# A change to a kernel

A Trainium2 kernel in raw Bass. Each change is traced through the code before it is run; then its result is given, and at the end why.

## The inputs

The reference program's inputs, by name, type and shape:

~~~text
x: float32 [8, 128, 256]
ctx_2048: float32 [8, 128, 256]
mask_BxS2_bk0: bool [8, 128]
L0_attn_Wq: float32 [256, 256]
L0_attn_bq: float32 [256]
L0_attn_Wk: float32 [256, 64]
L0_attn_bk: float32 [64]
L0_attn_Wv: float32 [256, 64]
L0_attn_bv: float32 [64]
L0_attn_Wo: float32 [64, 256]
L0_attn_bo: float32 [256]
L0_ffn_w_gate_up: float32 [1408, 256]
L0_ffn_w_down: float32 [256, 704]
~~~

## The kernel

This version passes the check below. Parts that the changes do not touch are left out, as marked.

~~~python
from contextlib import ExitStack
import numpy as np
import concourse.bass as bass
from concourse import mybir
F32 = mybir.dt.float32
F32R = mybir.dt.float32r
BF16 = mybir.dt.bfloat16
I16 = mybir.dt.int16
U8 = mybir.dt.uint8
ALU = mybir.AluOpType
ACT = mybir.ActivationFunctionType
AX = mybir.AxisListType
N_Q, N_KV = 16, 4
LN_EPS = 1e-5
QMAX = 127.0
Q_EPS = 1e-8
MASKED = -1e30
ATTENTION = (0, 1, 2, 3, 4)
FFN = (0, 1, 2, 3, 4, 5)
def rope_table(tokens, d):
    inv_freq = (1.0 / np.float32(10000.0) ** (np.arange(d // 2, dtype=np.float32) * np.float32(2.0) / np.float32(d)))
    emb = np.arange(tokens, dtype=np.float32)[:, None] * inv_freq.astype(np.float32)[None, :]
    cos, sin = np.cos(emb), np.sin(emb)
    return np.concatenate([cos, cos, -sin, sin], axis=1).astype(np.float32)
def decoder_layer(nc, x, ctx_in, mask, Wq, bq, Wk, bk, Wv, bv, Wo, bo, w_gu, w_down, rope, out):
    B, T, D = x.shape
    P = 128
    G = N_Q // N_KV
    H = N_KV
    DH = D // N_Q
    CKV = H * DH
    DC = D // P
    FF = w_down.shape[1]
    WT = 2 * FF // P
    FH = FF // 2
    FC = -(-FF // P)
    FL = FF - (FC - 1) * P
    QKV = 3 * CKV
    W1_FIRST = 4
    SELF_SCALE = 1.0 / float(np.sqrt(np.float32(DH)))
    CROSS_SCALE = 1.0 / float(np.sqrt(np.float32(D)))
    assert T == P and B % 2 == 0 and 2 * FF % P == 0 and FH <= 512 and WT == B + 3
    with ExitStack() as stack:
        def sb(name, shape, dt=F32):
            return stack.enter_context(nc.sbuf_tensor(name, shape, dt))
        ident = sb("ident", [P, P])
        ident_b = sb("ident_b", [P, P], BF16)
        causal = sb("causal", [P, H, T], BF16)
        ones = sb("ones", [P, P])
        ones_b = sb("ones_b", [3, P], BF16)
        exp_first = sb("exp_first", [1, 1])
        big_row = sb("big_row", [1, P], BF16)
        pow_exp = sb("pow_exp", [P, B])
        rope_sb = sb("rope_sb", [P, 4 * (DH // 2)])
        wq_raw = sb("wq_raw", [P, DC, D])
        wk_raw = sb("wk_raw", [P, DC, CKV])
        wqkv = sb("wqkv", [P, DC, QKV])
# ... lines 58 to 83 left out
        ln1_mv = sb("ln1_mv", [P, B, 2])
        ln1_var = sb("ln1_var", [P, B])
        ln1_negmean = sb("ln1_negmean", [P, B])
        ln1_affine = sb("ln1_affine", [P, B, 2])
        ln1_now = [sb(f"ln1_now{i}", [P, 2]) for i in range(2)]
        xn1 = [sb(f"xn1_{i}", [P, D]) for i in range(2)]
        xn1_T = sb("xn1_T", [P, DC, T])
        rot_cos = sb("rot_cos", [P, 2 * CKV])
        rot_sin = sb("rot_sin", [P, 2 * CKV])
        qk_rot = sb("qk_rot", [P, 2 * CKV])
        v_ones = [sb(f"v_ones{i}", [P, H, DH + 1]) for i in range(2)]
        head_block = sb("head_block", [CKV, H, T])
        qk_T = [sb(f"qk_T{i}", [CKV, 2, T]) for i in range(2)]
        k_block = [sb(f"k_block{i}", [CKV, H, T]) for i in range(2)]
        s_negmax = sb("s_negmax", [P, H])
        s_shifted = sb("s_shifted", [P, H, T])
        p_self = [sb(f"p_self{i}", [P, H, T]) for i in range(2)]
        p_self_T = sb("p_self_T", [P, H, T])
        y_rsum = sb("y_rsum", [P, H])
        y_aug = sb("y_aug", [P, CKV + 1])
        y_T = sb("y_T", [CKV + 1, T])
        x1_sum = sb("x1_sum", [P, 1])
        x1_negmean = [sb(f"x1_negmean{i}", [P, 1]) for i in range(2)]
# ... lines 107 to 139 left out
        h_amax = sb("h_amax", [P, 1])
        h_max_scaled = sb("h_max_scaled", [P, 1])
        h_scale = [sb(f"h_scale{i}", [P, 1]) for i in range(2)]
        h_scale_d = [sb(f"h_scale_d{i}", [P, 1]) for i in range(2)]
        h_inv = sb("h_inv", [P, 1])
        h_factor = [sb(f"h_factor{i}", [P, 1]) for i in range(2)]
        h_int = sb("h_int", [P, FF], I16)
        h_T = sb("h_T", [P, FC, T], BF16)
        ffn = [sb(f"ffn{i}", [P, D]) for i in range(2)]
        bank = [stack.enter_context(nc.psum_tensor(f"bank{i}", [P, 512], F32)) for i in range(8)]
        ps_lnw = bank[0]
        ps_qkv = bank[1]
        ps_c = bank[2]
        ps_s = bank[3]
        ps_p = bank[4]
        ps_y = bank[5]
        ps_xc = bank[6]
        ps_r = bank[7]
        YT0, YO0 = P, 2 * P
        ps_w2 = [bank[1], bank[3]]
        ps_w2_row = bank[4]
        ps_x = bank[0]
        ps_gate = [bank[1], bank[3]]
        ps_up = [bank[4], bank[5]]
        ps_h = bank[6]
        ps_d = bank[2]
        names = """waits_passed ident_zero ident_ready ident_b_ready causal_zero causal_ready const_ready pow_exp_ready
            wqkv_q wqkv_ready bias_q b_parts_ready excluded_ready any_valid_ready valid_psum valid_ready
            ln1_stats_done ln1_mv_done ln1_var_ready ln1_rstd_done ln1_ready exp_loaded b_step ln1_now_ready zeros_ready
            xn1_ready xn1_transposed xn1_T_ready qkv_done rot_cos_done rot_sin_done qk_ready v_ready
            qk_transposed qk_T_ready k_block_ready head_rows head_block_ready
            scores_done negmax_done shifted_ready p_ready p_transposed p_T_ready y_done y_rsum_done y_ready
            y_transposed y_T_ready attn_done x1_ready
            x1_negmean_done x1_sumsq_done ln2_var_done ln2_rstd_ready c_scale_ready xc_ready xc_transposed xc_T_ready
            cross_scores_done cross_negmax_done cross_bias_ready cross_p_ready cross_p_transposed cross_p_T_ready
            readout_done cross_rsum_done cross_factor_done x2_ready
            w1_amax_done w1_scale_done w1_inv_ready w1_int_ready w1_q_ready w1_transposed w1_hi_ready w1_lo_ready
            w2_amax_done w2_scale_done w2_inv_ready w2_int_ready w2_diag_ready w2_transposed w2_evacuated w2_T_ready
            w2_row_done w2_row_ready
            ln3_stats_done ln3_mv_done ln3_var_ready ln3_rstd_ready xn3_ready x_amax_done x_scale_done x_scale_h_ready x_inv_ready
            x_int_ready x_transposed x_T_ready gate_done up_done gate_ready up_ready hid_ready
# ... lines 181 to 183 left out
        s = {n: stack.enter_context(nc.semaphore(n)) for n in names}
        x_in_loaded = [stack.enter_context(nc.semaphore(f"x_in_loaded{i}")) for i in range(2)]
        ctx_loaded = [stack.enter_context(nc.semaphore(f"ctx_loaded{i}")) for i in range(2)]
        out_stored = [stack.enter_context(nc.semaphore(f"out_stored{i}")) for i in range(2)]
        def done(eng, name, j):
            eng.wait_ge(s[name], j + 1)
        def free(eng, name, j, back=1):
            if type(j) is int and j < back:
                return
            eng.wait_ge(s[name], j + 1 - back)
        def passed(eng):
            eng.sem_inc(s["waits_passed"], 1)
        def at(half, u, back):
            q = (u - back) // 2
            return 2 * half + (u - back), (u - back) % 2, half + q
        block = stack.enter_context(nc.Block())
        @block.sync
        def _(sp):
            def load_x(j, par):
                sp.dma_start(x_in[par][:, :], x[j]).then_inc(x_in_loaded[par], 16)
            def load_ctx(j, par):
                sp.dma_start(ctx_sb[par][:, :], ctx_in[j]).then_inc(ctx_loaded[par], 16)
            load_x(0, 0)
            sp.dma_start(b_raw[:, 0:D], bq.unsqueeze(0).to_broadcast([3, D])).then_inc(s["bias_loaded"], 16)
            sp.dma_start(b_raw[:, D:D + CKV], bk.unsqueeze(0).to_broadcast([3, CKV])).then_inc(s["bias_loaded"], 16)
            sp.dma_start(b_raw[:, D + CKV:D + 2 * CKV], bv.unsqueeze(0).to_broadcast([3, CKV])).then_inc(s["bias_loaded"], 16)
            sp.dma_start(wq_raw[:, :, :], Wq.rearrange("(c p) n -> p c n", p=P)).then_inc(s["wqkv_loaded"], 16)
            sp.dma_start(wk_raw[:, :, :], Wk.rearrange("(c p) n -> p c n", p=P)).then_inc(s["wqkv_loaded"], 16)
# ... lines 212 to 216 left out
            sp.dma_start(resid[:, :, :], x.rearrange("b t d -> t b d")).then_inc(s["resid_loaded"], 16)
            sp.dma_start(mask_row[:, :], mask.rearrange("b t -> (b t)").unsqueeze(0)).then_inc(s["mask_loaded"], 16)
            sp.dma_start(wo_aug[0:CKV, :], Wo).then_inc(s["wo_loaded"], 16)
            sp.dma_start(wo_aug[CKV:CKV + 1, :], bo.unsqueeze(0)).then_inc(s["wo_loaded"], 16)
            sp.dma_start(w1_raw[:, W1_FIRST:WT, :], w1_tiles[:, W1_FIRST:WT, :]).then_inc(s["w1_loaded"], 16)
            load_ctx(0, 0)
# ... lines 223 to 247 left out
        def _(pe):
            def transpose_xn1(half, u):
                k, par, n = at(half, u, 0)
                free(pe, "w1_lo_ready", 2 * k if type(k) is int and k < 3 else k + 3)
                done(pe, "xn1_ready", k)
                for c in range(DC):
                    last = nc.tensor.transpose(ps_lnw[:, c * T:(c + 1) * T], xn1[par][:, c * P:(c + 1) * P], ident[:, :])
                last.then_inc(s["xn1_transposed"], 1)
# ... lines 256 to 266 left out
                for c in range(DC):
                    last = nc.tensor.matmul(ps_qkv[:, 0:QKV], xn1_T[:, c, :], wqkv[:, c, :],
                                            start=False, stop=c == DC - 1)
                last.then_inc(s["qkv_done"], 1)
            def transpose_qk(half, u):
                k, _, _ = at(half, u, 0)
                done(pe, "qk_ready", k)
                passed(pe)
                for i in range(2):
                    last = nc.tensor.transpose(ps_qkv[0:CKV, D + i * T:D + (i + 1) * T],
                                               qk_rot[:, i * CKV:(i + 1) * CKV], ident[:, :])
                last.then_inc(s["qk_transposed"], 1)
            def self_scores(half, u):
                j, par, _ = at(half, u, 0)
                nc.tensor.matmul(ps_s[:, :], ident_b[:, :], causal[:, :, :], start=True, stop=False)
                done(pe, "k_block_ready", j)
                nc.tensor.matmul(ps_s[:, :], qk_T[par][:, 0, :], k_block[par][:, :, :],
                                 start=False, stop=True).then_inc(s["scores_done"], 1)
            def transpose_p(half, u):
                j, par, _ = at(half, u, 1)
                done(pe, "p_ready", j)
                for h in range(H):
                    last = nc.tensor.transpose(ps_p[:, h * T:(h + 1) * T], p_self[par][:, h, :], ident[:, :])
                last.then_inc(s["p_transposed"], 1)
            def weigh_values(half, u):
                j, par, _ = at(half, u, 1)
                done(pe, "p_T_ready", j)
                free(pe, "x1_ready", j)
                for h in range(H):
                    last = nc.tensor.matmul(ps_y[:, h * (DH + 1):(h + 1) * (DH + 1)], p_self_T[:, h, :],
                                            v_ones[par][:, h, :], start=True, stop=True)
                last.then_inc(s["y_done"], 1)
            def transpose_y(half, u):
                j, _, _ = at(half, u, 2)
                done(pe, "y_ready", j)
                nc.tensor.transpose(ps_y[0:CKV + 1, YT0:YT0 + T], y_aug[:, :], ident[:, :]).then_inc(s["y_transposed"], 1)
            def project_out(half, u):
                j, _, _ = at(half, u, 2)
                done(pe, "y_T_ready", j)
                nc.tensor.matmul(ps_y[:, YO0:YO0 + D], y_T[:, :], wo_aug[:, :],
                                 start=True, stop=True).then_inc(s["attn_done"], 1)
            def transpose_xc(half, u):
                j, par, n = at(half, u, 3)
                done(pe, "xc_ready", j)
                pe.wait_ge(ctx_loaded[par], 16 * (n + 1))
                for c in range(DC):
                    nc.tensor.transpose(ps_xc[:, c * T:(c + 1) * T], xc[par][:, c * P:(c + 1) * P], ident[:, :])
                for c in range(DC):
                    last = nc.tensor.transpose(ps_xc[:, D + c * T:D + (c + 1) * T],
                                               ctx_sb[par][:, c * P:(c + 1) * P], ident[:, :])
                last.then_inc(s["xc_transposed"], 1)
            def cross_scores(half, u):
                j, _, _ = at(half, u, 3)
                done(pe, "xc_T_ready", j)
                nc.tensor.matmul(ps_c[:, 0:T], big_row[0:1, :], excluded[0:1, bass.ds(j * T, T)], start=True, stop=False)
                for c in range(DC):
                    last = nc.tensor.matmul(ps_c[:, 0:T], xc_T[:, c, :], xc_T[:, DC + c, :],
                                            start=False, stop=c == DC - 1)
                last.then_inc(s["cross_scores_done"], 1)
            def transpose_cross_p(half, u):
                j, par, _ = at(half, u, 4)
                done(pe, "cross_p_ready", j)
                nc.tensor.transpose(ps_r[:, 0:T], p_cross[par][:, :], ident[:, :]).then_inc(s["cross_p_transposed"], 1)
            def readout(half, u):
                j, par, _ = at(half, u, 4)
                done(pe, "cross_p_T_ready", j)
                nc.tensor.matmul(ps_r[:, D:2 * D], p_cross_T[:, :], ctx_sb[par][:, :],
                                 start=True, stop=True).then_inc(s["readout_done"], 1)
            def attention_slot(half, u, stages=ATTENTION, tiles=()):
                if 2 in stages:
                    transpose_y(half, u)
                if 4 in stages:
                    transpose_cross_p(half, u)
                if 0 in stages:
                    transpose_xn1(half, u)
                if 2 in stages:
                    project_out(half, u)
                if 0 in stages:
                    project(half, u)
                if 3 in stages:
                    transpose_xc(half, u)
                if 1 in stages:
                    transpose_p(half, u)
                for o, par in tiles:
                    transpose_w1(o, par)
                if 0 in stages:
                    transpose_qk(half, u)
                if 4 in stages:
                    readout(half, u)
                if 3 in stages:
                    cross_scores(half, u)
                if 1 in stages:
                    weigh_values(half, u)
                if 0 in stages:
                    self_scores(half, u)
            def ps16(ps):
                return ps[:, :].bitcast(BF16)
# ... lines 364 to 367 left out
            pe.wait_ge(s["ident_b_ready"], 1)
            pe.wait_ge(s["causal_ready"], 1)
            attention_slot(0, 0, (0,), [(0, 0), (1, 1)])
            attention_slot(0, 1, (0, 1), [(2, 0), (3, 1)])
            pe.wait_ge(s["wo_loaded"], 32)
            attention_slot(1, 0, (0, 1, 2), [(4, 0), (5, 1)])
            pe.wait_ge(s["any_valid_ready"], 1)
            nc.tensor.matmul(ps_r[:, 0:B], ones[0:1, :], any_valid[0:1, :], start=True, stop=True).then_inc(s["valid_psum"], 1)
            pe.wait_ge(s["excluded_ready"], 1)
            attention_slot(1, 1, (0, 1, 2, 3), [(6, 0)])
# ... lines 378 to 391 left out
            nc.tensor.matmul(ps_w2_row[:, 0:D], ones[:, :], w2_diag[:, :, :],
                             start=True, stop=True).then_inc(s["w2_row_done"], 1)
            def transpose_x(half, u):
                k, par, _ = at(half, u, 0)
# ... lines 396 to 461 left out
        def _(act):
            def evacuate_xn1(half, u):
                k, _, _ = at(half, u, 0)
                done(act, "xn1_transposed", k)
                nc.scalar.copy(xn1_T[:, :, :], ps_lnw[:, 0:D].rearrange("p (c t) -> p c t", c=DC)).then_inc(s["xn1_T_ready"], 1)
            def upper_w1(o):
                done(act, "w1_transposed", o)
                nc.scalar.copy(w1_hi[:, :, bass.ds(o * P, P)],
                               ps_lnw[:, D:2 * D].rearrange("p (c t) -> p c t", c=DC)).then_inc(s["w1_hi_ready"], 1)
            def evacuate_qk(half, u):
                k, par, _ = at(half, u, 0)
                done(act, "qk_transposed", k)
                nc.scalar.copy(qk_T[par][:, :, :], ps_qkv[0:CKV, D:2 * D].rearrange("p (i t) -> p i t", i=2)).then_inc(s["qk_T_ready"], 1)
            def exp_self(half, u):
                j, par, _ = at(half, u, 1)
                done(act, "shifted_ready", j)
                nc.scalar.activation(p_self[par][:, :, :], s_shifted[:, :, :], ACT.Exp, scale=SELF_SCALE).then_inc(s["p_ready"], 1)
            def evacuate_p(half, u):
                j, _, _ = at(half, u, 1)
                done(act, "p_transposed", j)
                nc.scalar.copy(p_self_T[:, :, :], ps_p[:, :].rearrange("p (h t) -> p h t", h=H)).then_inc(s["p_T_ready"], 1)
            def evacuate_y(half, u):
                j, _, _ = at(half, u, 2)
                done(act, "y_transposed", j)
                nc.scalar.copy(y_T[:, :], ps_y[0:CKV + 1, YT0:YT0 + T]).then_inc(s["y_T_ready"], 1)
            def centre(half, u):
                j, par, _ = at(half, u, 2)
                done(act, "x1_negmean_done", j)
                nc.scalar.activation(xc[par][:, :], resid[:, j, :], ACT.Identity, bias=x1_negmean[par][:, 0:1]).then_inc(s["xc_ready"], 1)
            def square(half, u):
                j, par, _ = at(half, u, 2)
                nc.scalar.activation(x1_square[:, :], resid[:, j, :], ACT.Square, bias=x1_negmean[par][:, 0:1],
                                     accum_out=x1_sumsq[par][:, 0:1]).then_inc(s["x1_sumsq_done"], 1)
            def evacuate_xc(half, u):
                j, _, _ = at(half, u, 3)
                done(act, "xc_transposed", j)
                nc.scalar.copy(xc_T[:, :, :], ps_xc[:, :].rearrange("p (c t) -> p c t", c=2 * DC)).then_inc(s["xc_T_ready"], 1)
            def exp_cross(half, u):
                j, par, _ = at(half, u, 3)
                done(act, "cross_bias_ready", j)
                nc.scalar.activation(p_cross[par][:, :], ps_c[:, 0:T], ACT.Exp, bias=c_bias[:, 0:1], scale=c_scale[par][:, 0:1],
                                     accum_out=c_sum[par][:, 0:1]).then_inc(s["cross_p_ready"], 1)
            def evacuate_cross_p(half, u):
                j, _, _ = at(half, u, 4)
                done(act, "cross_p_transposed", j)
                nc.scalar.copy(p_cross_T[:, :], ps_r[:, 0:T]).then_inc(s["cross_p_T_ready"], 1)
            def quantise_w1(o, par):
                done(act, "w1_inv_ready", o)
                free(act, "w1_q_ready", o, 2)
                nc.scalar.mul(w1_int[par][:, :], w1_raw[:, o, :], w1_inv[par][:, 0:1]).then_inc(s["w1_int_ready"], 1)
            def attention_slot(half, u, stages=ATTENTION, tiles=()):
                if 2 in stages:
                    evacuate_y(half, u)
                if 4 in stages:
                    evacuate_cross_p(half, u)
                if 0 in stages:
                    evacuate_xn1(half, u)
                for o, par in tiles:
                    quantise_w1(o, par)
                if 1 in stages:
                    exp_self(half, u)
                if 3 in stages:
                    evacuate_xc(half, u)
                for o, par in tiles:
                    upper_w1(o)
                if 0 in stages:
                    evacuate_qk(half, u)
                if 1 in stages:
                    evacuate_p(half, u)
                if 2 in stages:
                    centre(half, u)
                    square(half, u)
                if 3 in stages:
                    exp_cross(half, u)
# ... lines 536 to 549 left out
            def quantise_h(half, u):
                j, par, _ = at(half, u, 3)
                free(act, "h_transposed", j)
                done(act, "h_factor_ready", j)
                nc.scalar.mul(h_int[:, :], hid[par][:, :], h_factor[par][:, 0:1]).then_inc(s["h_int_ready"], 1)
            def evacuate_x(half, u):
                j, _, _ = at(half, u, 1)
                free(act, "up_done", j)
                done(act, "x_transposed", j)
                nc.scalar.copy(x_int_T[:, :, :], ps_x[:, 0:D // 2].bitcast(I16).rearrange("p (c t) -> p c t", c=DC)).then_inc(s["x_T_ready"], 1)
            def silu_gate(half, u):
                j, par, _ = at(half, u, 1)
                done(act, "gate_done", j)
                for i in range(2):
                    last = nc.scalar.activation(gate[par][:, i, :], ps_gate[i][:, 0:FH], ACT.Silu, scale=x_scale[par][:, 0:1])
                last.then_inc(s["gate_ready"], 1)
            def evacuate_up(half, u):
                j, par, _ = at(half, u, 1)
                done(act, "up_done", j)
                for i in range(2):
                    last = nc.scalar.copy(up[par][:, i, :], ps_up[i][:, 0:FH])
                last.then_inc(s["up_ready"], 1)
            def quantise_x(half, u):
                j, par, _ = at(half, u, 0)
                done(act, "x_inv_ready", j)
                nc.scalar.mul(x_int[par][:, :], xn3[par][:, :], x_inv[par][:, 0:1]).then_inc(s["x_int_ready"], 1)
# ... lines 576 to 602 left out
        @block.vector
        def _(dve):
            def broadcast(ap, n):
                return ap.unsqueeze(2).to_broadcast([ap.shape[0], ap.shape[1], n])
            nc.vector.memset(ones[:, :], 1.0).then_inc(s["const_ready"], 1)
            nc.vector.memset(ones_b[:, :], 1.0).then_inc(s["const_ready"], 1)
            nc.vector.memset(big_row[:, :], -MASKED).then_inc(s["const_ready"], 1)
            nc.vector.memset(pow_exp[:, :], -0.5).then_inc(s["pow_exp_ready"], 1)
            nc.vector.memset(y_aug[:, :], 1.0)
            for i in range(2):
                last = nc.vector.memset(v_ones[i][:, :, :], 1.0)
            last.then_inc(s["zeros_ready"], 1)
            def stats_1(first, n, count):
                dve.wait_ge(s["ln1_stats_done"], n)
                for j in range(first, n):
                    last = nc.vector.bn_aggr(ln1_mv[:, j, :], ln1_stats[:, j, :])
                last.then_inc(s["ln1_mv_done"], 1)
                dve.wait_ge(s["ln1_mv_done"], count)
                nc.vector.tensor_scalar(ln1_negmean[:, first:n], ln1_mv[:, first:n, 0], -1.0, None, ALU.mult)
                nc.vector.tensor_scalar(ln1_var[:, first:n], ln1_mv[:, first:n, 1], LN_EPS, None, ALU.add).then_inc(s["ln1_var_ready"], 1)
            dve.wait_ge(x_in_loaded[0], 16)
            nc.vector.bn_stats(ln1_stats[:, 0, :], x_in[0][:, :]).then_inc(s["ln1_stats_done"], 1)
            stats_1(0, 1, 1)
            dve.wait_ge(s["ident_ready"], 1)
            nc.vector.tensor_copy(ident_b[:, :], ident[:, :]).then_inc(s["ident_b_ready"], 1)
            dve.wait_ge(s["bias_loaded"], 48)
            for h in range(H):
# ... lines 630 to 637 left out
            for i in range(2):
# ... lines 639 to 641 left out
                nc.vector.tensor_tensor(rests[i + 1][:, :], rests[i][:, :], b_upper[:, :], ALU.subtract).then_inc(s["b_step"], 1)
            nc.vector.tensor_scalar(b_sum[:, :], b_qkv[:, :], ident[0:3, 0:1], None, ALU.mult).then_inc(s["b_step"], 1)
            dve.wait_ge(s["b_step"], 6)
            nc.vector.scalar_tensor_tensor(b_sum[:, :], b_rest[0][:, :], ident[0:3, 1:2], b_sum[:, :], ALU.mult, ALU.add).then_inc(s["b_step"], 1)
            dve.wait_ge(s["b_step"], 7)
            nc.vector.scalar_tensor_tensor(b_parts[:, :], b_rest[1][:, :], ident[0:3, 2:3], b_sum[:, :],
                                           ALU.mult, ALU.add).then_inc(s["b_parts_ready"], 1)
            dve.wait_ge(s["wqkv_loaded"], 48)
            for c in range(DC):
# ... lines 651 to 657 left out
            last.then_inc(s["wqkv_ready"], 1)
            dve.wait_ge(x_in_loaded[1], 16)
            nc.vector.bn_stats(ln1_stats[:, 1, :], x_in[1][:, :]).then_inc(s["ln1_stats_done"], 1)
            stats_1(1, 2, 2)
            cos_hf = rope_sb[:, 0:DH].unsqueeze(1).to_broadcast([P, 2 * H, DH])
            sin_thf = rope_sb[:, DH:2 * DH].rearrange("p (t f) -> p t f", t=2)
            heads = ps_qkv[:, 0:2 * CKV].rearrange("p (h d) -> p h d", d=DH)
            swapped = ps_qkv[:, 0:2 * CKV].rearrange("p (h t f) -> p t h f", t=2, f=DH // 2)
            rs = rot_sin[:, :].rearrange("p (h t f) -> p t h f", t=2, f=DH // 2)
            def rotate_parts(half, u):
                k, par, _ = at(half, u, 0)
                done(dve, "qkv_done", k)
                nc.vector.tensor_tensor(rot_cos[:, :].rearrange("p (h d) -> p h d", d=DH), heads, cos_hf,
                                        ALU.mult).then_inc(s["rot_cos_done"], 1)
                for t in range(2):
                    last = nc.vector.tensor_tensor(rs[:, t], swapped[:, 1 - t],
                                                   sin_thf[:, t].unsqueeze(1).to_broadcast([P, 2 * H, DH // 2]), ALU.mult)
                last.then_inc(s["rot_sin_done"], 1)
                nc.vector.tensor_copy(v_ones[par][:, :, 0:DH],
                                      ps_qkv[:, 2 * CKV:QKV].rearrange("p (h d) -> p h d", h=H)).then_inc(s["v_ready"], 1)
            def rotate_sum(half, u):
                k, _, _ = at(half, u, 0)
                done(dve, "rot_sin_done", k)
                nc.vector.tensor_tensor(qk_rot[:, :], rot_cos[:, :], rot_sin[:, :], ALU.add).then_inc(s["qk_ready"], 1)
            scores = ps_s[:, :].rearrange("p (h t) -> p h t", h=H)
            def max_scores(half, u):
                j, _, _ = at(half, u, 1)
                done(dve, "scores_done", j)
                nc.vector.tensor_reduce(s_negmax[:, :], scores, AX.X, ALU.max, negate=True).then_inc(s["negmax_done"], 1)
            def shift_scores(half, u):
                j, _, _ = at(half, u, 1)
                done(dve, "negmax_done", j)
                free(dve, "p_ready", j)
                nc.vector.tensor_tensor(s_shifted[:, :, :], scores, broadcast(s_negmax[:, :], T), ALU.add).then_inc(s["shifted_ready"], 1)
            def invert_sum(half, u):
                j, _, _ = at(half, u, 1)
                y = ps_y[:, 0:H * (DH + 1)].rearrange("p (h e) -> p h e", h=H)
                done(dve, "y_done", j)
                nc.vector.reciprocal(y_rsum[:, :], y[:, :, DH]).then_inc(s["y_rsum_done"], 1)
            def normalise_y(half, u):
                j, _, _ = at(half, u, 1)
                y = ps_y[:, 0:H * (DH + 1)].rearrange("p (h e) -> p h e", h=H)
                done(dve, "y_rsum_done", j)
                nc.vector.tensor_tensor(y_aug[:, 0:CKV].rearrange("p (h d) -> p h d", h=H), y[:, :, 0:DH],
                                        broadcast(y_rsum[:, :], DH), ALU.mult).then_inc(s["y_ready"], 1)
            def residual_1(half, u):
                j, par, _ = at(half, u, 2)
                done(dve, "attn_done", j)
                nc.vector.scalar_tensor_tensor(resid[:, j, :], ps_y[:, YO0:YO0 + D], 1.0, resid[:, j, :], ALU.mult, ALU.add,
                                               accum_out=x1_sum[:, 0:1]).then_inc(s["x1_ready"], 1)
            def mean_1(half, u):
                j, par, _ = at(half, u, 2)
                done(dve, "x1_ready", j)
                nc.vector.tensor_scalar(x1_negmean[par][:, :], x1_sum[:, :], -1.0 / D, None, ALU.mult).then_inc(s["x1_negmean_done"], 1)
            def scale_cross(half, u):
                j, par, _ = at(half, u, 3)
                done(dve, "ln2_rstd_ready", j)
                nc.vector.tensor_scalar(c_scale[par][:, :], ln2_rstd[par][:, :], CROSS_SCALE, None, ALU.mult).then_inc(s["c_scale_ready"], 1)
            def max_cross(half, u):
                j, _, _ = at(half, u, 3)
                done(dve, "cross_scores_done", j)
                nc.vector.tensor_reduce(c_negmax[:, :], ps_c[:, 0:T], AX.X, ALU.max, negate=True).then_inc(s["cross_negmax_done"], 1)
            def bias_cross(half, u):
                j, par, _ = at(half, u, 3)
                done(dve, "cross_negmax_done", j)
                nc.vector.tensor_scalar(c_bias[:, :], c_negmax[:, :], c_scale[par][:, 0:1], None, ALU.mult).then_inc(s["cross_bias_ready"], 1)
            def invert_cross_sum(half, u):
                j, par, _ = at(half, u, 4)
                done(dve, "cross_p_ready", j)
                nc.vector.reciprocal(c_rsum[:, :], c_sum[par][:, :]).then_inc(s["cross_rsum_done"], 1)
            def factor_cross(half, u):
                j, _, _ = at(half, u, 4)
                done(dve, "cross_rsum_done", j)
                nc.vector.tensor_tensor(c_factor[:, :], c_rsum[:, :], valid[:, bass.ds(j, 1)], ALU.mult).then_inc(s["cross_factor_done"], 1)
            def residual_2(half, u):
                j, _, _ = at(half, u, 4)
                done(dve, "cross_factor_done", j)
                done(dve, "readout_done", j)
                nc.vector.scalar_tensor_tensor(resid[:, j, :], ps_r[:, D:2 * D], c_factor[:, 0:1], resid[:, j, :],
                                               ALU.mult, ALU.add).then_inc(s["x2_ready"], 1)
            def amax_w1(o, par):
                nc.vector.tensor_reduce(w1_amax[par][:, :], w1_raw[:, o, :], AX.X, ALU.max,
                                        apply_absolute_value=True).then_inc(s["w1_amax_done"], 1)
            def scale_w1(o, par):
                done(dve, "w1_amax_done", o)
                free(dve, "w1_q_ready", o, 2)
                nc.vector.tensor_scalar(w1_scale[par][:, :], w1_amax[par][:, :], 1.0 / QMAX, Q_EPS, ALU.mult, ALU.max).then_inc(s["w1_scale_done"], 1)
            def invert_w1(o, par):
                done(dve, "w1_scale_done", o)
                nc.vector.reciprocal(w1_inv[par][:, :], w1_scale[par][:, :]).then_inc(s["w1_inv_ready"], 1)
            def lower_w1(o):
                done(dve, "w1_hi_ready", o)
                nc.vector.tensor_tensor(w1_lo[:, :, bass.ds(o * P, P)], ps_lnw[:, D:2 * D].rearrange("p (c t) -> p c t", c=DC),
                                        w1_hi[:, :, bass.ds(o * P, P)].bitcast(F32), ALU.subtract).then_inc(s["w1_lo_ready"], 1)
            def attention_slot(half, u, stages=ATTENTION, tiles=()):
                for o, par in tiles:
                    amax_w1(o, par)
                for o, par in tiles:
                    scale_w1(o, par)
                for o, par in tiles:
                    invert_w1(o, par)
                if 1 in stages:
                    max_scores(half, u)
                    shift_scores(half, u)
                if 0 in stages:
                    rotate_parts(half, u)
                    rotate_sum(half, u)
                if 2 in stages:
                    residual_1(half, u)
                    mean_1(half, u)
                for o, par in tiles:
                    lower_w1(o)
                if 4 in stages:
                    invert_cross_sum(half, u)
                    factor_cross(half, u)
                    residual_2(half, u)
                if 3 in stages:
                    scale_cross(half, u)
                    max_cross(half, u)
                    bias_cross(half, u)
                if 1 in stages:
                    invert_sum(half, u)
                    normalise_y(half, u)
# ... lines 781 to 822 left out
            def stats_3(half, u):
                k, _, _ = at(half, u, 0)
                nc.vector.bn_stats(ln3_stats[:, :], resid[:, k, :]).then_inc(s["ln3_stats_done"], 1)
            def mean_var_3(half, u):
                k, _, _ = at(half, u, 0)
                done(dve, "ln3_stats_done", k)
                passed(dve)
                nc.vector.bn_aggr(ln3_mv[:, :], ln3_stats[:, :]).then_inc(s["ln3_mv_done"], 1)
            def var_eps_3(half, u):
                k, par, _ = at(half, u, 0)
                done(dve, "ln3_mv_done", k)
                nc.vector.tensor_scalar(ln3_var[par][:, :], ln3_mv[:, 1:2], LN_EPS, None, ALU.add).then_inc(s["ln3_var_ready"], 1)
# ... lines 835 to 841 left out
            def keep_x_scale(half, u):
                j, par, _ = at(half, u, 2)
                done(dve, "x_scale_done", j)
                nc.vector.tensor_copy(x_scale_h[par][:, :], x_scale[par][:, :]).then_inc(s["x_scale_h_ready"], 1)
            def scale_x(half, u):
                k, par, _ = at(half, u, 0)
                done(dve, "x_amax_done", k)
                free(dve, "gate_ready", k, 2)
                nc.vector.tensor_scalar(x_scale[par][:, :], x_amax[:, :], 1.0 / QMAX, Q_EPS, ALU.mult, ALU.max).then_inc(s["x_scale_done"], 1)
            def invert_x_scale(half, u):
                k, par, _ = at(half, u, 0)
                done(dve, "x_scale_done", k)
                nc.vector.reciprocal(x_inv[par][:, :], x_scale[par][:, :]).then_inc(s["x_inv_ready"], 1)
            def scale_h(half, u):
# ... lines 856 to 861 left out
                done(dve, "h_max_done", j)
                nc.vector.tensor_scalar(h_scale[par][:, :], h_max_scaled[:, :], 1.0 / QMAX, Q_EPS, ALU.mult, ALU.max).then_inc(s["h_scale_done"], 1)
            def invert_h_scale(half, u):
                j, par, _ = at(half, u, 3)
                done(dve, "h_scale_done", j)
                nc.vector.reciprocal(h_inv[:, :], h_scale[par][:, :]).then_inc(s["h_inv_done"], 1)
            def factor_h(half, u):
                j, par, _ = at(half, u, 3)
                done(dve, "h_inv_done", j)
                nc.vector.tensor_tensor(h_factor[par][:, :], h_inv[:, :], x_scale_h[par][:, :], ALU.mult).then_inc(s["h_factor_ready"], 1)
            def evacuate_h(half, u):
                j, par, _ = at(half, u, 4)
# ... lines 874 to 880 left out
            def scale_down(half, u):
# ... lines 882 to 885 left out
                nc.vector.scalar_tensor_tensor(ffn[par][:, :], ps_d[:, 0:D], h_scale_d[par][:, 0:1], w2_scale_row[:, :],
                                               ALU.mult, ALU.mult).then_inc(s["ffn_ready"], 1)
            def ffn_slot(half, u, stages=FFN):
                if 0 in stages:
# ... lines 890 to 909 left out
                if 2 in stages:
                    scale_h(half, u)
            dve.wait_ge(s["x2_ready"], 4)
            ffn_slot(0, 0, (0,))
            attention_slot(B // 2 + 1, 0, (3, 4))
# ... lines 915 to 928 left out
        @block.gpsimd
        def _(pool):
            nc.gpsimd.memset(ident[:, :], 0.0).then_inc(s["ident_zero"], 1)
            pool.wait_ge(s["ident_zero"], 1)
            nc.gpsimd.affine_select(out=ident[:, :], in_=ident[:, :], compare_op=ALU.not_equal, fill=1.0, base=0,
                                    pattern=[[-1, P]], channel_multiplier=1).then_inc(s["ident_ready"], 1)
            nc.gpsimd.memset(causal[:, :, :], 0.0).then_inc(s["causal_zero"], 1)
            pool.wait_ge(s["causal_zero"], 1)
            nc.gpsimd.affine_select(out=causal[:, :, :], in_=causal[:, :, :], compare_op=ALU.is_ge, fill=MASKED, base=0,
                                    pattern=[[0, H], [-1, T]], channel_multiplier=1).then_inc(s["causal_ready"], 1)
            nc.gpsimd.memset(head_block[:, :, :], 1.0).then_inc(s["head_rows"], 1)
            pool.wait_ge(s["head_rows"], 1)
            nc.gpsimd.affine_select(out=head_block[:, :, :], in_=head_block[:, :, :], compare_op=ALU.is_ge, fill=0.0,
                                    base=0, pattern=[[-DH, H], [0, T]], channel_multiplier=1).then_inc(s["head_rows"], 1)
            pool.wait_ge(s["head_rows"], 2)
            nc.gpsimd.affine_select(out=head_block[:, :, :], in_=head_block[:, :, :], compare_op=ALU.is_ge, fill=0.0,
                                    base=DH - 1, pattern=[[DH, H], [0, T]], channel_multiplier=-1).then_inc(s["head_block_ready"], 1)
            def rstd_1(first, n, count):
                pool.wait_ge(s["ln1_var_ready"], count)
                nc.gpsimd.tensor_tensor(ln1_affine[:, first:n, 0], ln1_var[:, first:n], pow_exp[:, first:n], ALU.pow).then_inc(s["ln1_rstd_done"], 1)
                pool.wait_ge(s["ln1_rstd_done"], count)
                nc.gpsimd.tensor_tensor(ln1_affine[:, first:n, 1], ln1_negmean[:, first:n], ln1_affine[:, first:n, 0], ALU.mult).then_inc(s["ln1_ready"], 1)
                pool.wait_ge(s["ln1_ready"], count)
            def norm_1(half, u):
                k, par, n = at(half, u, 0)
                nc.gpsimd.tensor_copy(ln1_now[par][:, :], ln1_affine[:, k, :]).then_inc(s["ln1_now_ready"], 1)
                done(pool, "ln1_now_ready", k)
                pool.wait_ge(x_in_loaded[par], 16 * (n + 1))
                passed(pool)
                nc.gpsimd.tensor_scalar(xn1[par][:, :], x_in[par][:, :], ln1_now[par][:, 0:1], ln1_now[par][:, 1:2],
                                        ALU.mult, ALU.add).then_inc(s["xn1_ready"], 1)
            def block_keys(half, u):
                k, par, _ = at(half, u, 0)
                done(pool, "qk_T_ready", k)
                nc.gpsimd.tensor_tensor(k_block[par][:, :, :], qk_T[par][:, 1, :].unsqueeze(1).to_broadcast([CKV, H, T]),
                                        head_block[:, :, :], ALU.mult).then_inc(s["k_block_ready"], 1)
            def rstd_2(half, u):
                j, par, _ = at(half, u, 3)
                done(pool, "x1_sumsq_done", j)
                passed(pool)
                nc.gpsimd.tensor_scalar(ln2_var[par][:, :], x1_sumsq[par][:, :], 1.0 / D, LN_EPS, ALU.mult, ALU.add).then_inc(s["ln2_var_done"], 1)
                done(pool, "ln2_var_done", j)
                nc.gpsimd.tensor_tensor(ln2_rstd[par][:, :], ln2_var[par][:, :], pow_exp[:, 0:1], ALU.pow).then_inc(s["ln2_rstd_ready"], 1)
            def rescale_w1(o, par):
                done(pool, "w1_int_ready", o)
                free(pool, "w1_transposed", o, 2)
                passed(pool)
                nc.gpsimd.tensor_scalar(w1_q[par][:, :], w1_int[par][:, :], w1_scale[par][:, 0:1], 1.0,
                                        ALU.mult, ALU.mult).then_inc(s["w1_q_ready"], 1)
            def attention_slot(half, u, stages=ATTENTION, tiles=()):
                if 0 in stages:
                    norm_1(half, u)
                if 3 in stages:
                    rstd_2(half, u)
                for o, par in tiles:
                    rescale_w1(o, par)
                if 0 in stages:
                    block_keys(half, u)
            pool.wait_ge(s["pow_exp_ready"], 1)
            rstd_1(0, 1, 1)
            pool.wait_ge(s["head_block_ready"], 1)
            attention_slot(0, 0, (0,), [(0, 0), (1, 1)])
            rstd_1(1, 2, 2)
            attention_slot(0, 1, (0, 1), [(2, 0), (3, 1)])
            rstd_1(2, B, 3)
            attention_slot(1, 0, (0, 1, 2), [(4, 0), (5, 1)])
            attention_slot(1, 1, (0, 1, 2, 3), [(6, 0)])
            with pool.Fori(2, B // 2) as half:
                for u in (0, 1):
                    attention_slot(half, u, tiles=[(2 * half + u + 3, 1 - u)])
            attention_slot(B // 2, 0, (1, 2, 3, 4))
            attention_slot(B // 2, 1, (2, 3, 4))
            def rstd_3(half, u):
                k, par, _ = at(half, u, 0)
                done(pool, "ln3_var_ready", k)
                nc.gpsimd.tensor_tensor(ln3_rstd[par][:, :], ln3_var[par][:, :], pow_exp[:, 0:1], ALU.pow).then_inc(s["ln3_rstd_ready"], 1)
            def hidden(half, u):
                j, par, _ = at(half, u, 2)
                done(pool, "up_ready", j)
                free(pool, "h_int_ready", j, 2)
                nc.gpsimd.tensor_tensor(hid[par][:, :].rearrange("p (i f) -> p i f", i=2), gate[par][:, :, :], up[par][:, :, :],
                                        ALU.mult).then_inc(s["hid_ready"], 1)
            def add_residual(half, u):
                j, par, n = at(half, u, 5)
                done(pool, "ffn_ready", j)
                nc.gpsimd.tensor_tensor(resid[:, j, :], ffn[par][:, :], resid[:, j, :], ALU.add).then_inc(s["y_out_ready"], 1)
            def ffn_slot(half, u, stages=FFN):
                if 0 in stages:
# ... lines 1017 to 1037 left out
_INS = ["x", "ctx_2048", "mask_BxS2_bk0", "L0_attn_Wq", "L0_attn_bq", "L0_attn_Wk", "L0_attn_bk", "L0_attn_Wv",
        "L0_attn_bv", "L0_attn_Wo", "L0_attn_bo", "L0_ffn_w_gate_up", "L0_ffn_w_down"]
def kernel(**inputs):
# ... lines 1041 to 1046 left out
    for name in _INS:
        a = _np.ascontiguousarray(inputs[name])
        arrays[f"in_{name}"] = a
        args.append(nc.dram_tensor(f"in_{name}", a.shape, _mybir.dt.from_np(a.dtype), kind="ExternalInput").ap())
    B, T, D = inputs["x"].shape
    a = rope_table(T, D // N_Q)
    arrays["rope"] = a
    args.append(nc.dram_tensor("rope", a.shape, _mybir.dt.from_np(a.dtype), kind="ExternalInput").ap())
    args.append(nc.dram_tensor("out_x", (B, T, D), _mybir.dt.float32, kind="ExternalOutput").ap())
# ... lines 1056 to 1058 left out
~~~

## The check

Each version is built for the chip and then run in the instruction-level simulator with its race detector on. The run must end, and the outputs must be finite and agree with the reference within bounds. A version can fail by a data race, a semaphore race, a deadlock, NaN or inf, wrong values, a read of memory that it has not written, or a refusal by the build. The simulator fills memory that was never written with NaN and refuses most reads of bytes that still belong to an earlier tile.

## Change 1, to the kernel above

~~~diff
--- before.py
+++ after.py
@@ -36,6 +36,7 @@
     FC = -(-FF // P)
     FL = FF - (FC - 1) * P
     QKV = 3 * CKV
+    HP = P // H
     W1_FIRST = 4
     SELF_SCALE = 1.0 / float(np.sqrt(np.float32(DH)))
     CROSS_SCALE = 1.0 / float(np.sqrt(np.float32(D)))
@@ -90,11 +91,9 @@
         xn1_T = sb("xn1_T", [P, DC, T])
         rot_cos = sb("rot_cos", [P, 2 * CKV])
         rot_sin = sb("rot_sin", [P, 2 * CKV])
-        qk_rot = sb("qk_rot", [P, 2 * CKV])
+        qk_rot = sb("qk_rot", [P, 2, H, HP])
         v_ones = [sb(f"v_ones{i}", [P, H, DH + 1]) for i in range(2)]
-        head_block = sb("head_block", [CKV, H, T])
-        qk_T = [sb(f"qk_T{i}", [CKV, 2, T]) for i in range(2)]
-        k_block = [sb(f"k_block{i}", [CKV, H, T]) for i in range(2)]
+        qk_T = [sb(f"qk_T{i}", [P, 2, T]) for i in range(2)]
         s_negmax = sb("s_negmax", [P, H])
         s_shifted = sb("s_shifted", [P, H, T])
         p_self = [sb(f"p_self{i}", [P, H, T]) for i in range(2)]
@@ -167,7 +166,7 @@
             wqkv_q wqkv_ready bias_q b_parts_ready excluded_ready any_valid_ready valid_psum valid_ready
             ln1_stats_done ln1_mv_done ln1_var_ready ln1_rstd_done ln1_ready exp_loaded b_step ln1_now_ready zeros_ready
             xn1_ready xn1_transposed xn1_T_ready qkv_done rot_cos_done rot_sin_done qk_ready v_ready
-            qk_transposed qk_T_ready k_block_ready head_rows head_block_ready
+            qk_transposed qk_T_ready
             scores_done negmax_done shifted_ready p_ready p_transposed p_T_ready y_done y_rsum_done y_ready
             y_transposed y_T_ready attn_done x1_ready
             x1_negmean_done x1_sumsq_done ln2_var_done ln2_rstd_ready c_scale_ready xc_ready xc_transposed xc_T_ready
@@ -273,15 +272,18 @@
                 done(pe, "qk_ready", k)
                 passed(pe)
                 for i in range(2):
-                    last = nc.tensor.transpose(ps_qkv[0:CKV, D + i * T:D + (i + 1) * T],
-                                               qk_rot[:, i * CKV:(i + 1) * CKV], ident[:, :])
+                    last = nc.tensor.transpose(ps_qkv[:, D + i * T:D + (i + 1) * T],
+                                               qk_rot[:, i], ident[:, :])
                 last.then_inc(s["qk_transposed"], 1)
             def self_scores(half, u):
                 j, par, _ = at(half, u, 0)
                 nc.tensor.matmul(ps_s[:, :], ident_b[:, :], causal[:, :, :], start=True, stop=False)
-                done(pe, "k_block_ready", j)
-                nc.tensor.matmul(ps_s[:, :], qk_T[par][:, 0, :], k_block[par][:, :, :],
-                                 start=False, stop=True).then_inc(s["scores_done"], 1)
+                done(pe, "qk_T_ready", j)
+                for h in range(H):
+                    rows = slice(h * HP, h * HP + DH)
+                    last = nc.tensor.matmul(ps_s[:, h * T:(h + 1) * T], qk_T[par][rows, 0, :], qk_T[par][rows, 1, :],
+                                            start=False, stop=h == H - 1)
+                last.then_inc(s["scores_done"], 1)
             def transpose_p(half, u):
                 j, par, _ = at(half, u, 1)
                 done(pe, "p_ready", j)
@@ -471,7 +473,7 @@
             def evacuate_qk(half, u):
                 k, par, _ = at(half, u, 0)
                 done(act, "qk_transposed", k)
-                nc.scalar.copy(qk_T[par][:, :, :], ps_qkv[0:CKV, D:2 * D].rearrange("p (i t) -> p i t", i=2)).then_inc(s["qk_T_ready"], 1)
+                nc.scalar.copy(qk_T[par][:, :, :], ps_qkv[:, D:2 * D].rearrange("p (i t) -> p i t", i=2)).then_inc(s["qk_T_ready"], 1)
             def exp_self(half, u):
                 j, par, _ = at(half, u, 1)
                 done(act, "shifted_ready", j)
@@ -609,6 +611,7 @@
             nc.vector.memset(big_row[:, :], -MASKED).then_inc(s["const_ready"], 1)
             nc.vector.memset(pow_exp[:, :], -0.5).then_inc(s["pow_exp_ready"], 1)
             nc.vector.memset(y_aug[:, :], 1.0)
+            nc.vector.memset(qk_rot[:, :, :, :], 0.0)
             for i in range(2):
                 last = nc.vector.memset(v_ones[i][:, :, :], 1.0)
             last.then_inc(s["zeros_ready"], 1)
@@ -664,6 +667,8 @@
             heads = ps_qkv[:, 0:2 * CKV].rearrange("p (h d) -> p h d", d=DH)
             swapped = ps_qkv[:, 0:2 * CKV].rearrange("p (h t f) -> p t h f", t=2, f=DH // 2)
             rs = rot_sin[:, :].rearrange("p (h t f) -> p t h f", t=2, f=DH // 2)
+            def by_head(rot):
+                return rot[:, :].rearrange("p (i h d) -> p i h d", i=2, h=H)
             def rotate_parts(half, u):
                 k, par, _ = at(half, u, 0)
                 done(dve, "qkv_done", k)
@@ -678,7 +683,7 @@
             def rotate_sum(half, u):
                 k, _, _ = at(half, u, 0)
                 done(dve, "rot_sin_done", k)
-                nc.vector.tensor_tensor(qk_rot[:, :], rot_cos[:, :], rot_sin[:, :], ALU.add).then_inc(s["qk_ready"], 1)
+                nc.vector.tensor_tensor(qk_rot[:, :, :, 0:DH], by_head(rot_cos), by_head(rot_sin), ALU.add).then_inc(s["qk_ready"], 1)
             scores = ps_s[:, :].rearrange("p (h t) -> p h t", h=H)
             def max_scores(half, u):
                 j, _, _ = at(half, u, 1)
@@ -936,13 +941,6 @@
             pool.wait_ge(s["causal_zero"], 1)
             nc.gpsimd.affine_select(out=causal[:, :, :], in_=causal[:, :, :], compare_op=ALU.is_ge, fill=MASKED, base=0,
                                     pattern=[[0, H], [-1, T]], channel_multiplier=1).then_inc(s["causal_ready"], 1)
-            nc.gpsimd.memset(head_block[:, :, :], 1.0).then_inc(s["head_rows"], 1)
-            pool.wait_ge(s["head_rows"], 1)
-            nc.gpsimd.affine_select(out=head_block[:, :, :], in_=head_block[:, :, :], compare_op=ALU.is_ge, fill=0.0,
-                                    base=0, pattern=[[-DH, H], [0, T]], channel_multiplier=1).then_inc(s["head_rows"], 1)
-            pool.wait_ge(s["head_rows"], 2)
-            nc.gpsimd.affine_select(out=head_block[:, :, :], in_=head_block[:, :, :], compare_op=ALU.is_ge, fill=0.0,
-                                    base=DH - 1, pattern=[[DH, H], [0, T]], channel_multiplier=-1).then_inc(s["head_block_ready"], 1)
             def rstd_1(first, n, count):
                 pool.wait_ge(s["ln1_var_ready"], count)
                 nc.gpsimd.tensor_tensor(ln1_affine[:, first:n, 0], ln1_var[:, first:n], pow_exp[:, first:n], ALU.pow).then_inc(s["ln1_rstd_done"], 1)
@@ -957,11 +955,6 @@
                 passed(pool)
                 nc.gpsimd.tensor_scalar(xn1[par][:, :], x_in[par][:, :], ln1_now[par][:, 0:1], ln1_now[par][:, 1:2],
                                         ALU.mult, ALU.add).then_inc(s["xn1_ready"], 1)
-            def block_keys(half, u):
-                k, par, _ = at(half, u, 0)
-                done(pool, "qk_T_ready", k)
-                nc.gpsimd.tensor_tensor(k_block[par][:, :, :], qk_T[par][:, 1, :].unsqueeze(1).to_broadcast([CKV, H, T]),
-                                        head_block[:, :, :], ALU.mult).then_inc(s["k_block_ready"], 1)
             def rstd_2(half, u):
                 j, par, _ = at(half, u, 3)
                 done(pool, "x1_sumsq_done", j)
@@ -982,11 +975,8 @@
                     rstd_2(half, u)
                 for o, par in tiles:
                     rescale_w1(o, par)
-                if 0 in stages:
-                    block_keys(half, u)
             pool.wait_ge(s["pow_exp_ready"], 1)
             rstd_1(0, 1, 1)
-            pool.wait_ge(s["head_block_ready"], 1)
             attention_slot(0, 0, (0,), [(0, 0), (1, 1)])
             rstd_1(1, 2, 2)
             attention_slot(0, 1, (0, 1), [(2, 0), (3, 1)])
~~~

### Trace

1. Hunks in order.
- Constants: `HP = P // H`.
- Buffers: `qk_rot` becomes [P, 2, H, HP]; `head_block` and `k_block` go; `qk_T` grows to P partitions.
- Names: `k_block_ready`, `head_rows` and `head_block_ready` go.
- `transpose_qk`: the output covers all partitions of `ps_qkv`, columns D to 2D, and the input is `qk_rot[:, i]`.
- `self_scores`: waits on `qk_T_ready`; four matmuls on row slices replace one, all into `ps_s` (bank[3]).
- `evacuate_qk`: copies 128 partitions.
- DVE: a new zero memset of `qk_rot`; `by_head`; `rotate_sum` writes `[..., 0:DH]`.
- Pool: the `head_block` construction, its wait, `block_keys` and its `qk_T_ready` wait go.

2. Sizes. `ps_xc[:, :]` is split into 2*DC chunks of T=128 in 512 columns, so DC=2 and D=256. Then DH=16, CKV=64, QKV=192 and HP=32. Head slices are rows 0:16, 32:48, 64:80 and 96:112. SBUF: `qk_rot` grows by 512 bytes per partition, while `head_block` (2048) and two `k_block` (4096) go. Space shrinks.

3. Who writes the padding of `qk_rot`? `nc.vector.memset(qk_rot[:, :, :, :], 0.0)` covers all 256 columns. `rotate_sum` writes 16 of every 32. Is the memset complete before it? Between them DVE waits on its own later increments, such as `ln1_mv_done` and `rot_sin_done`, and its queue is FIFO. `done(pe, "qk_ready", k)` then carries this to PE. Both transposes read only written bytes.

4. Is the DVE add legal? Out is [128, 2, 4, 16], and i step 128 equals 4 times h step 32, so i and h merge. The inputs are contiguous. Three free dimensions at most, with both inputs in SBUF from partition 0. Column i*64+h*16+d goes to i*128+h*32+d, the right head.

5. Transpose: `qk_rot[:, i]` is [128, 4, 32], 128 contiguous columns, and the output is [128, 128] fp32 at columns 256 to 511. This fits the bank. Whether the builder takes a three-dimensional input for a transpose is not shown; the machine's element order is sound. It now writes quadrants 2 and 3 too. Does DVE still read the bank? The V copy is before `rotate_sum` on DVE, and PE waits for `qk_ready`, so those reads are finished. The bits it clears matter only to a finished group; how `project` opens the next one is partly left out, though its transpose neighbour cleared quadrants 0 and 1 before as well.

6. Reuse of `qk_rot` and `qk_T`. For k=0, 1 and a middle k=5: `rotate_sum(k+1)` follows `qkv_done` k+1, issued on PE after `transpose_qk(k)`. ACT writes `qk_T[par]` for k+2 after `qk_transposed` reaches k+3; PE matmuls complete in program order, so `self_scores(k)` has finished reading. The last k=B-1 has no successor. Both orders hold.

7. The Pool lost `done(pool, "qk_T_ready", k)`. Did it protect `xn1[par]`? `norm_1(k+2)` overwrites what `transpose_xn1(k)` reads. Pool still runs `rescale_w1`, which waits `w1_int_ready`. ACT's slot runs `evacuate_xn1` (with `done(act, "xn1_transposed", k)`) before `quantise_w1`. In slot 0, `w1_int_ready` ≥ 1 therefore implies `xn1_transposed` ≥ 1. Slots 0, 1 and 2 carry two tiles, slot 3 one, and loop slot k=4 tile 7. Every stage-0 slot has a tile, so `norm_1(k+1)` already follows the transposes of k. `ln1_now` is used by Pool alone. This suspicion closes.

8. `ln2_rstd[par]`: `rstd_2` for j+2 waits on `x1_sumsq_done`, which depends on `mean_1` of j+2 in slot j+4. `scale_cross(j)` is in slot j+3, earlier on DVE. This closes without `block_keys`. `waits_passed` keeps its increment sites.

9. `ps_s` against DVE's reads: before `self_scores(j)`, PE passed `done(pe, "p_ready", j)` for j-1 in `transpose_p`, and `p_ready` follows `shifted_ready`. The causal matmul may overwrite the bank. At j=0 there is no earlier reader.

10. Values in `ps_s`: the causal matmul with `start=True` covers 512 columns and 128 partitions, clearing and then setting every bit. Each head's matmul with `start=False` adds to 128 of those columns. The sum over 16 rows is the head's dot product, as the block mask gave. Arithmetically the scores are right, and `stop` on the last head alone changes nothing in hardware.

11. Now the four matmuls as the array sees them. `rows = slice(h * HP, h * HP + DH)` gives both operands start partitions 0, 32, 64 and 96, K=16. These are legal starts. The row tile is taken from the start partition, so the four run in four different row groups. The Trainium skill (TensorE: Matmul & The Clock Gate) says such matmuls run concurrently, starts about 4 ns apart. Completing in program order does not mean one ends before the next starts.

12. Where do they write? `ps_s[:, h * T:(h + 1) * T]` is bytes 512h to 512h+511 of bank[3], on all four quadrants. All four share the bank and every quadrant; only columns differ. The Trainium skill (PSUM — Partial Sum Buffer) states that different row tiles may not access one PSUM bank at the same time, that software must synchronise them, and that two writes from different row tiles of one tiling mode into one bank × quadrant raise `PSUM_COLLISION`, at four or more columns. Here 128 columns each.

13. Does anything separate them? Inside the loop there is no wait and no increment between h=0, 1, 2 and 3; `last.then_inc(s["scores_done"], 1)` comes only after the fourth. Disjoint columns do not help. The old code contracted over rows 0 to 63 in one instruction, so its writes had no such neighbour. In slot 0 the h=0 and h=1 matmuls already form the pair, and each later stage-0 slot repeats it.

14. Neighbours: the causal matmul uses all 128 rows, so it overlaps every row group and has no disjoint tile of its own. Other PE instructions in the slot keep full operands or other banks. No wait cycle appears: `qk_T_ready` comes from ACT after `qk_transposed`, already issued by PE. The removed names have no printed waiter left.

15. Weighing: buffers, reuse, removed waits and arithmetic close. The first fault met is the unordered write by distinct row tiles to bank[3] in the first `self_scores`, present in every stage-0 slot. The forecast is a PSUM bank conflict reported as a data race. The doubt is whether the simulator models concurrent row tiles, since numerically the result would be right; a lesser doubt is the shape of the transpose input.

Verdict before the run: it fails with a data race (chance of passing: 32 in 100).

### Result

The version failed with a data race.

~~~text
PsumBankConflict: PSUM bank conflict (core 0): PE WRITE(bank3) and the earlier PE WRITE(bank3) both use PSUM bank 3, partitions 0-31, and nothing orders them: the earlier instruction is PE instruction #13 and engine PE is only synchronized with PE instructions through #11. PSUM collision: two Tensor Engine matmuls from different row tiles (stationary operands at SBUF partitions 0 and 32, tiling mode 32x128) write the same PSUM bank quadrant (partitions 0-127 and 0-127) without ordering. The PE array runs different row tiles of one tiling mode concurrently; on trn2 this is NRT error 1004 (PSUM_COLLISION) at 4 or more fp32 columns per matmul and silently wrong sums at 1-2 columns.
Prior Instruction I-195 :  PE Matmult wait:S[qk_T_ready]>=1 out=[dt.float32@bank3_set:[[512, 128], [1, 128]]] in=[dt.float32@qk_T0_set+128:[[256, 16], [1, 128]], dt.float32@qk_T0_set:[[256, 16], [1, 128]]] start_tensor_calc=False stop_tensor_calc=False tile_size=(32, 128) tile_position=(0, 0) 
Current Instruction I-196 :  PE Matmult out=[dt.float32@bank3_set+128:[[512, 128], [1, 128]]] in=[dt.float32@qk_T0_set+8320:[[256, 16], [1, 128]], dt.float32@qk_T0_set+8192:[[256, 16], [1, 128]]] start_tensor_calc=False stop_tensor_calc=False tile_size=(32, 128) tile_position=(32, 0) 
~~~

## Trying a fix

Steps 12 and 13 found this fault. I-195 and I-196 are heads 0 and 1 in the first `self_scores`, at SBUF partitions 0 and 32, both writing bank3. Each later head needs a wait for the preceding matmul's completion, since no bank is free to separate them.

~~~diff
--- before.py
+++ after.py
@@ -167,5 +167,5 @@
             ln1_stats_done ln1_mv_done ln1_var_ready ln1_rstd_done ln1_ready exp_loaded b_step ln1_now_ready zeros_ready
             xn1_ready xn1_transposed xn1_T_ready qkv_done rot_cos_done rot_sin_done qk_ready v_ready
-            qk_transposed qk_T_ready
+            qk_transposed qk_T_ready head_scored0 head_scored1 head_scored2
             scores_done negmax_done shifted_ready p_ready p_transposed p_T_ready y_done y_rsum_done y_ready
             y_transposed y_T_ready attn_done x1_ready
@@ -281,8 +281,10 @@
                 done(pe, "qk_T_ready", j)
                 for h in range(H):
+                    if h > 0:
+                        done(pe, f"head_scored{h - 1}", j)
                     rows = slice(h * HP, h * HP + DH)
                     last = nc.tensor.matmul(ps_s[:, h * T:(h + 1) * T], qk_T[par][rows, 0, :], qk_T[par][rows, 1, :],
                                             start=False, stop=h == H - 1)
-                last.then_inc(s["scores_done"], 1)
+                    last.then_inc(s["scores_done" if h == H - 1 else f"head_scored{h}"], 1)
             def transpose_p(half, u):
                 j, par, _ = at(half, u, 1)
~~~

Each of the first three heads increments its own semaphore once per sequence, and the next head waits for `j + 1`, so every pair of row tiles within one sequence is ordered, in the loop as well. The last head alone raises `scores_done`, whose count is unchanged. Three semaphores replace the three that the change removed. No wait precedes its increment in PE order. The remaining risk is a fault hidden behind this first slot, such as one from the Pool's lost wait. Chance of passing: 86 in 100.

The patched version passed the check.

The run confirms that waiting for `head_scored0`, `head_scored1` and `head_scored2` orders the four head matmuls in every stage-0 slot; it was not run on a chip. The patch cures the fault. All four write one bank, so the full chain is needed. It gives up overlap between heads, and keeps the padded layout and the removal of `block_keys`. The Pool's lost wait hid no fault the check could find. No other printed place splits a matmul so.

## Why change 1 failed

The deciding rule is in the message and in the Trainium skill's PSUM page: different row tiles of one tiling mode may not write one bank and quadrant at once. Before the change, one matmul over 64 rows wrote all the head scores, so no such pair existed.

A chip would be harmed too: at 128 columns per matmul, the page and the message both give error 1004.

The trace in hindsight. Steps 11 to 13 decided it, and they hold. The failing run settles both doubts of step 15: the simulator does model concurrent row tiles, and the build accepted the transpose input `qk_rot[:, i]`, since the run reached the score matmuls. Step 5 touched the partly left-out `project` and said so; the failure settled nothing about it, but the patched version passed with the wider transposes in place. The same run bears out steps 7 and 8 on the removed Pool wait, and step 10 on the values.

To carry over. When one matmul is split into several whose operands lie in different row tiles, as here at partitions 0, 32, 64 and 96, check that any two from different row tiles of one tiling mode write different PSUM banks or different quadrants of one bank, or that a wait or an explicit drain holds the later one until the earlier one's completion; disjoint columns of one bank and quadrant are not enough.
